# Two attention layers with mixture-of-experts over image and text tokens

A Trainium2 kernel in raw Bass, and a series of changes to it. Each change is traced through the code, then its result is given.

The kernel joins 36 image tokens and 32 text tokens for each of 16 batches into 1088 tokens, held in `h` as nine tiles of up to 128 rows. Two rounds of `attention(l)` normalise the tiles, transpose them, form scores, take a softmax with its row maximum and add the projected result back; a top-2 choice of 16 experts runs between the rounds and a smaller 8-expert stage after them. Each engine has its own program: the matmul engine writes products and transposes to PSUM, the scalar and vector engines move them out and compute on them, the GPSIMD engine forms the reciprocal deviations, and the sync engine issues many of the DMAs. Counting semaphores such as `xn_done`, `turn_sb`, `h_sb` and `max_done` carry every order between engines, and the few PSUM banks are reused many times under those counts.

## The inputs

The reference program's inputs, by name, type and shape:

~~~text
x: float32 [16, 3, 96, 96]
txt: float32 [16, 32, 192]
L0_tok_W: float32 [192, 768]
L0_attn_norm_scale: float32 [192]
L0_attn_norm_bias: float32 [192]
L0_attn_W_attn: float32 [192, 576]
L0_attn_b_attn: float32 [576]
L0_attn_W_proj: float32 [192, 192]
L0_attn_b_proj: float32 [192]
L0_attn_sinks: float32 [12]
L0_attn_rezero: float32 [1]
L0_ffn_Wr: float32 [16, 192]
L0_ffn_W1: float32 [16, 192, 768]
L0_ffn_b1: float32 [16, 768]
L0_ffn_W2: float32 [16, 768, 192]
L0_ffn_b2: float32 [16, 192]
L1_attn_qkv_weight: float32 [576, 192]
L1_attn_qkv_bias: float32 [576]
L1_attn_proj_weight: float32 [192, 192]
L1_attn_proj_bias: float32 [192]
L1_ffn_enc_w: float32 [192, 64]
L1_ffn_enc_b: float32 [64]
L1_ffn_sw_w: float32 [64, 8]
L1_ffn_sw_b: float32 [8]
L1_ffn_w1: float32 [8, 192, 64]
L1_ffn_b1: float32 [8, 64]
L1_ffn_w2: float32 [8, 64, 192]
L1_ffn_b2: float32 [8, 192]
~~~

## The kernel

This version passes the check below. Parts that the changes do not touch are left out, as marked.

~~~python
from contextlib import ExitStack
import concourse.bass as bass
from concourse import mybir
ALU = mybir.AluOpType
ACT = mybir.ActivationFunctionType
F32 = mybir.dt.float32
BF16 = mybir.dt.bfloat16
U32 = mybir.dt.uint32
I32 = mybir.dt.int32
AX_X = mybir.AxisListType.X
P = 128
B = 16
NPATCH = 36
NTXT = 32
T = NPATCH + NTXT
C = 192
C1 = C - P
C2 = C // 2
HEADS = 12
HD = C // HEADS
SLOT = 32
NG = HEADS // 4
PF = 6
TOK = B * T
NT = -(-TOK // P)
TOKP = NT * P
LASTN = TOK - (NT - 1) * P
HALFB = B // 2
HALFC = HALFB * NPATCH
E0, F0 = 16, 768
E1, R1 = 8, 64
FC = F0 // P
RC = E1 * R1 // P
TOPK = 2
S = P
NBLK = (TOPK * TOK + E0 * (S - 1)) // S
NPICK = TOPK * NT
MAXB = -(-TOK // S)
ROUND = 12582912.0
EPS = 1e-5
MASKED = -1.0e30
UPS = [(0, 384), (384, 768), (768, TOK)]
TURNS = [("x", 0), ("x", 1), ("x", 2), ("x", 3), ("x", 4), ("x", 5), ("n", 0), ("x", 6), ("n", 1), ("x", 7), ("n", 2),
         ("x", 8), ("n", 3), ("n", 4), ("n", 5), ("n", 6), ("n", 7), ("n", 8)]
TURN_AT = {turn: pos for pos, turn in enumerate(TURNS)}
H_BANK = [3, 4, 6, 3, 4, 6, 6, 6, 6]
QK_BANK = {1: 5}
TURN_BANK = {("x", 1): 3, ("x", 2): 4, ("n", 8): 3}
def rows_of(i):
    return P if i < NT - 1 else LASTN
def cols_of(i):
    return slice(i * P, i * P + rows_of(i))
def batch_cols(b):
    return slice(b * T, (b + 1) * T)
def last_tile(b):
    return (b * T + T - 1) // P
# ... lines 57 to 65 left out
def fusion_kernel(nc, t, out):
    with ExitStack() as ctx:
        def sb(name, shape, dt=F32):
            return ctx.enter_context(nc.sbuf_tensor(name, shape, dt))
        def sem(name):
            return ctx.enter_context(nc.semaphore(name))
        bank = [ctx.enter_context(nc.psum_tensor(f"bank{i}", [P, 512], F32)) for i in range(4)]
        quad = ctx.enter_context(nc.psum_tensor("quad", [P, 4, 512], F32))
# ... lines 74 to 189 left out
        ln_rows = nc.dram_tensor("ln_rows", (TOK, C), F32, kind="Internal").ap()
        PADROW = TOPK * TOKP
        y_rows = nc.dram_tensor("y_rows", (PADROW + NBLK * S, C), F32, kind="Internal").ap()
# ... lines 193 to 212 left out
        QKV_IN, ATTN_IN, LATE_IN = 16 * len(qkv_consts), 16 * len(attn_consts), 16 * len(late_consts)
        POOL_FILLS, DVE_FILLS, CONSTS = 8, 8, 3
        LNS = [(0, 4), (4, NT - 1)]
        def tile_no(l, i):
            return NT * l + i + 1
        def batch_no(l, b):
            return B * l + b + 1
        def turn_no(l, turn):
            return len(TURNS) * l + TURN_AT[turn] + 1
        def blk(m, k):
            return 2 * m + k, k % 2, m + k // 2 + 1
        def positive(x):
            return not isinstance(x, int) or x > 0
        block = ctx.enter_context(nc.Block())
        @block.sync
        def _(sp):
# ... lines 229 to 237 left out
            for dst, src in qkv_consts:
                sp.dma_start(dst, src).then_inc(qkv_in, 16)
            for dst, src in attn_consts:
                sp.dma_start(dst, src).then_inc(attn_in, 16)
            for dst, src in late_consts:
                sp.dma_start(dst, src).then_inc(late_in, 16)
            for lo, hi in LNS:
                sp.wait_ge(nx_done, hi)
                sp.dma_start(ln_rows[lo * P:hi * P].rearrange("(i p) c -> p i c", p=P),
                             xn_all[:, lo:hi, :]).then_inc(ln_stored, 16)
            sp.wait_ge(nx_done, NT)
            sp.dma_start(ln_rows[(NT - 1) * P:TOK], xn_all[0:LASTN, NT - 1, :]).then_inc(ln_stored, 16)
            def expert_of(j):
                e = sp.value_load(expert_i[0:1, bass.ds(j, 1)], min_val=0, max_val=E0 - 1)
                return bass.ds(e, 1)
# ... lines 253 to 289 left out
            for i in range(NT):
                sp.wait_ge(f_done, i + 1)
                sp.dma_start(rows[cols_of(i)], h[0:rows_of(i), i, :]).then_inc(out_sent, 16)
            sp.wait_ge(out_sent, 16 * NT)
        @block.gpsimd
        def _(pool):
# ... lines 296 to 298 left out
            nc.gpsimd.memset(XT1[0:C1, TOK:TOKP], 0.0).then_inc(pool_filled, 1)
            nc.gpsimd.memset(encT[:, :], 1.0).then_inc(pool_filled, 1)
            nc.gpsimd.memset(minus1[:, :], -1.0).then_inc(pool_filled, 1)
            for p in range(2):
# ... lines 303 to 305 left out
            rs_count = [1]
            def rstd_of(phase, lo, hi):
                n, cols = rows_of(hi - 1), slice(lo, hi)
                v, y, w = (x[0:n, phase, cols] for x in (rs_v, rs_y, rs_t))
                pool.wait_ge(stats_done[phase % 2], tile_no(phase // 2, hi - 1))
                nc.gpsimd.tensor_scalar(v, mv[0:n, phase, cols, 1], EPS, None, ALU.add).then_inc(rs_step, 1)
                pool.wait_ge(rs_step, rs_count[0] + 1)
                nc.gpsimd.tensor_tensor(y, v, halfm[0:n, 0:hi - lo], ALU.pow).then_inc(rs_step, 1)
                pool.wait_ge(rs_step, rs_count[0] + 2)
                nc.gpsimd.tensor_tensor(w, v, y, ALU.mult).then_inc(rs_step, 1)
# ... lines 316 to 319 left out
                pool.wait_ge(rs_step, rs_count[0] + 5)
                nc.gpsimd.tensor_tensor(rstd[0:n, phase, cols], w, y, ALU.mult).then_inc(rstd_done[phase % 2], hi - lo)
                rs_count[0] += 5
            def rope_add(i):
                n = rows_of(i)
                pool.wait_ge(rope_mul, i + 1)
                if i >= 2:
                    pool.wait_ge(kT_ps, i - 1)
                nc.gpsimd.tensor_tensor(qks[0:n, i % 2, :, 0:HD], rope_a[0:n, :, :], rope_b[0:n, :, :],
                                        ALU.add).then_inc(qk_done, 1)
            def add_ln(i):
                n = rows_of(i)
                pool.wait_ge(nx_done, i + 1)
                nc.gpsimd.tensor_tensor(h[0:n, i, :], h[0:n, i, :], xn_all[0:n, i, :], ALU.add).then_inc(hadd_done, 1)
            def attention(l):
                rstd_of(2 * l, 0, 1)
                rstd_of(2 * l, 1, 3)
                if l == 0:
                    pool.wait_ge(dve_filled, DVE_FILLS)
                    rope_add(0)
                    rope_add(1)
                rstd_of(2 * l, 3, 4)
                for b in range(B):
                    if b % 2 == 1:
                        if l == 0 and (b + 3) // 2 < NT:
                            rope_add((b + 3) // 2)
                        if (b + 1) // 2 + 3 < NT:
                            rstd_of(2 * l, (b + 1) // 2 + 3, (b + 1) // 2 + 4)
                        if l == 0 and b >= 5:
                            add_ln((b - 5) // 2)
                    elif b >= 4:
                        rstd_of(2 * l + 1, (b - 4) // 2, (b - 4) // 2 + 1)
                for i in range(6, NT):
                    rstd_of(2 * l + 1, i, i + 1)
                if l == 0:
                    for i in range(6, NT):
                        add_ln(i)
            pool.wait_ge(txt_in, 32)
            for dst, src in ((XT0, txt0), (XT1, txt1)):
                k = src.shape[0]
                nc.gpsimd.tensor_copy(dst[0:k, 0:TOK].rearrange("c (b t) -> c b t", t=T)[:, :, NPATCH:T],
                                      src[:, :].rearrange("c (b t) -> c b t", t=NTXT)).then_inc(txt_set, 1)
            pool.wait_ge(attn_in, ATTN_IN)
            nc.gpsimd.tensor_copy(kT[:, :, :, T], sinkcol[:, :].unsqueeze(2).to_broadcast([P, NG, B])).then_inc(consts_set, 1)
# ... lines 364 to 372 left out
            def take_waits():
                nc.gpsimd.tensor_tensor(tick[:, :], tokn[0:1, 0:1], tokn[0:1, 0:1], ALU.add)
# ... lines 375 to 410 left out
        def _(act):
            def keep_turn(l, turn):
                kind, i = turn
                n, src = rows_of(i), bank[TURN_BANK.get(turn, 0)]
                act.wait_ge(turn_ps, turn_no(l, turn))
                if l == 0 and kind == "x":
                    nc.scalar.activation(XT0[:, cols_of(i)], src[:, 0:n], ACT.Identity, bias=ln0[:, 1:2], scale=ln0[:, 0:1])
                    nc.scalar.activation(XT1[0:C1, cols_of(i)], src[0:C1, P:P + n], ACT.Identity, bias=ln1[:, 1:2],
                                         scale=ln1[:, 0:1]).then_inc(turn_sb, 1)
                else:
                    nc.scalar.copy(XT0[:, cols_of(i)], src[:, 0:n])
                    nc.scalar.copy(XT1[0:C1, cols_of(i)], src[0:C1, P:P + n]).then_inc(turn_sb, 1)
            def keep_code(g):
                lo, hi = UPS[g]
                act.wait_ge(enc_ps, g + 1)
                nc.scalar.copy(encT[0:R1, lo:hi], bank[5 + g][0:R1, 0:hi - lo]).then_inc(enc_sb, 1)
            def keep_h(tiles):
                for i in tiles:
                    act.wait_ge(hT_ps, i + 1)
                    nc.scalar.copy(h[0:rows_of(i), i, :], bank[H_BANK[i]][0:rows_of(i), 0:C]).then_inc(h_sb, 1)
            def attention(l):
                KW = T + 1 if l == 0 else T
                def keep_v(b):
                    act.wait_ge(v_ps, batch_no(l, b))
                    if batch_no(l, b) > 3:
                        act.wait_ge(pv_ps, batch_no(l, b) - 3)
                    nc.scalar.copy(vz[0:T, b % 3, :, 0:HD], bank[2][0:T, 0:C].rearrange("p (h d) -> p h d", d=HD)).then_inc(v_sb, 1)
                def keep_qk(i):
                    n = rows_of(i)
                    act.wait_ge(qT_ps, tile_no(l, i))
                    nc.scalar.copy(qT[:, :, cols_of(i)],
                                   bank[2][:, 0:NG * P].rearrange("p (g n) -> p g n", g=NG)[:, :, 0:n]).then_inc(qT_sb, 1)
                    act.wait_ge(kT_ps, tile_no(l, i))
                    src = bank[1][:, 0:NG * P].rearrange("p (g n) -> p g n", g=NG)
                    for b, t0, r0, n in pieces(i):
                        ins = nc.scalar.copy(kT[:, :, b, t0:t0 + n], src[:, :, r0:r0 + n])
                    ins.then_inc(kT_sb, 1)
                def exp(b):
                    act.wait_ge(sT_ps, batch_no(l, b))
                    if batch_no(l, b) > 2:
                        act.wait_ge(pv_ps, batch_no(l, b) - 2)
                    nc.scalar.activation(pT[0:KW, b % 2, :, :, :].rearrange("p j g q -> p j (g q)"), quad[0:KW, :, 0:NG * T],
                                         ACT.Exp, scale=0.25).then_inc(exp_done, 1)
                def keep_pv(b):
                    act.wait_ge(pv_ps, batch_no(l, b))
                    if batch_no(l, b) > 2:
                        act.wait_ge(pvT_ps, batch_no(l, b) - 2)
                    nc.scalar.copy(pvs[:, b % 2, :, :].rearrange("p g q -> p (g q)"), bank[3][:, 0:NG * T]).then_inc(pvs_sb, 1)
                def keep_o(b):
                    act.wait_ge(oT_ps, batch_no(l, b))
                    nc.scalar.copy(oT[0:C2, :, batch_cols(b)],
                                   bank[3][0:C2, 0:2 * T].rearrange("p (k q) -> p k q", k=2)).then_inc(oT_sb, 1)
                if l == 0:
                    keep_h(range(0, 3))
                    act.wait_ge(qkv_in, QKV_IN)
                keep_turn(l, ("x", 0))
                if l == 0:
                    keep_h(range(3, 5))
                keep_v(0)
                keep_turn(l, ("x", 1))
                keep_turn(l, ("x", 2))
                if l == 0:
                    keep_h(range(5, NT))
                keep_qk(0)
                for b in range(B):
                    if b + 1 < B:
                        keep_v(b + 1)
                    if b >= 1:
                        keep_pv(b - 1)
                    if b % 2 == 0 and b // 2 + 1 < NT:
                        keep_qk(b // 2 + 1)
                    exp(b)
                    if b >= 1:
                        keep_o(b - 1)
                    if b % 2 == 1 and (b + 1) // 2 + 2 < NT:
                        keep_turn(l, ("x", (b + 1) // 2 + 2))
                    if b % 2 == 0 and b >= 6:
                        keep_turn(l, ("n", (b - 6) // 2))
                keep_turn(l, ("n", 5))
                keep_pv(B - 1)
                if l:
                    keep_code(0)
                keep_turn(l, ("n", 6))
                keep_o(B - 1)
                if l:
                    keep_code(1)
                keep_turn(l, ("n", 7))
                keep_turn(l, ("n", 8))
            act.wait_ge(pool_filled, POOL_FILLS)
            nc.scalar.activation(warm[:, :], ones16[0:1, 0:1], ACT.Exp)
            act.wait_ge(front_ps, 2)
            cols = lambda x: x[:, 0:HALFC].rearrange("c (b t) -> c b t", t=NPATCH)
            tokens = lambda x: x[:, HALFB * T:TOK].rearrange("c (b t) -> c b t", t=T)[:, :, 0:NPATCH]
            nc.scalar.copy(tokens(XT0[:, :]), cols(bank[1][:, :]))
            nc.scalar.copy(tokens(XT1[0:C1, :]), cols(bank[2][C1:P, :])).then_inc(front_sb1, 1)
            act.wait_ge(dve_filled, DVE_FILLS)
            attention(0)
            act.wait_ge(route_step, 2)
            nc.scalar.activation(r1[:, :, :], r1[:, :, :], ACT.Exp).then_inc(route_exp, 1)
            def keep_block(m, k):
                j, p, u = blk(m, k)
                act.wait_ge(xg_ps, j + 1)
                if positive(j - 1):
                    act.wait_ge(hid_ps, 2 * (j - 1))
                nc.scalar.copy(xs0[p][:, :], bank[0][:, 0:S]).then_inc(xs_sb, 1)
                nc.scalar.copy(xs1[p][0:C1, :], bank[0][0:C1, S:2 * S]).then_inc(xs_sb, 1)
            def gelu_block(m, k):
                j, p, u = blk(m, k)
                if positive(j - 1):
                    act.wait_ge(blk_ps, j - 1)
                act.wait_ge(hid_ps, 2 * j + 1)
                nc.scalar.activation(columns[:, p * F0:p * F0 + 4 * S], bank[1 + 2 * p][:, 0:4 * S],
                                     ACT.Gelu).then_inc(hid_sb, 1)
                act.wait_ge(hid_ps, 2 * j + 2)
                nc.scalar.activation(columns[:, p * F0 + 4 * S:(p + 1) * F0], bank[2 + 2 * p][:, 0:2 * S],
                                     ACT.Gelu).then_inc(hid_sb, 1)
            keep_block(0, 0)
            keep_block(0, 1)
            gelu_block(0, 0)
            for k in range(1, 3):
                keep_block(0, k + 1)
                gelu_block(0, k)
            with act.Fori(1, NBLK // 2 - 1) as m:
                for k in range(1, 3):
                    keep_block(m, k + 1)
                    gelu_block(m, k)
            gelu_block(NBLK // 2 - 1, 1)
            nc.scalar.activation(warm[:, :], ones16[0:1, 0:1], ACT.Exp)
            attention(1)
            keep_code(2)
            act.wait_ge(r1_step, 3)
            nc.scalar.activation(r3[:, :, 0:E1], r1[:, :, 0:E1], ACT.Exp).then_inc(r1_exp, 1)
            for g in range(3):
                act.wait_ge(oneT_ps, g + 1)
                span = slice(g * 3 * P, (g + 1) * 3 * P)
                nc.scalar.activation(oneM16[:, span], bank[5 + g][0:E1, 0:3 * P], ACT.Identity,
                                     bias=minus1[:, 0:1]).then_inc(oneM_sb, 1)
                nc.scalar.copy(oneT[:, span], bank[5 + g][0:E1, 0:3 * P]).then_inc(oneT_sb, 1)
            for g, (lo, hi) in enumerate(UPS):
                for c in range(RC):
                    act.wait_ge(up_ps, g * RC + c + 1)
                    nc.scalar.activation(gm[:, c, lo:hi], bank[4 * (g % 2) + c][:, 0:hi - lo], ACT.Gelu).then_inc(gm_sb, 1)
        @block.vector
        def _(dve):
            def row_stats(phase, i):
                n, kind, k = rows_of(i), phase % 2, tile_no(phase // 2, i)
                if k > 1:
                    dve.wait_ge(stats_done[kind], k - 1)
                nc.vector.bn_stats(stats[0:n, kind, :], h[0:n, i, :]).then_inc(bn_done[kind], 1)
                dve.wait_ge(bn_done[kind], k)
                nc.vector.bn_aggr(mv[0:n, phase, i, :], stats[0:n, kind, :]).then_inc(stats_done[kind], 1)
            def normalise(phase, i, signal):
                n = rows_of(i)
                dve.wait_ge(stats_done[phase % 2], tile_no(phase // 2, i))
                dve.wait_ge(rstd_done[phase % 2], tile_no(phase // 2, i))
                nc.vector.tensor_scalar(xn_all[0:n, i, :], h[0:n, i, :], mv[0:n, phase, i, 0:1], rstd[0:n, phase, i:i + 1],
                                        ALU.subtract, ALU.mult).then_inc(signal, 1)
            def attention(l):
                KW = T + 1 if l == 0 else T
                def first_norm(i):
                    if l:
                        dve.wait_ge(turn_ps, turn_no(0, ("n", i)))
                        dve.wait_ge(ln_stored, 16 * (len(LNS) + 1))
                    normalise(2 * l, i, xn_done)
                def second_norm(i):
                    dve.wait_ge(turn_ps, turn_no(l, ("x", i)))
                    normalise(2 * l + 1, i, nx_done)
                def add_picks(i):
                    n = rows_of(i)
                    dve.wait_ge(hadd_done, i + 1)
                    dve.wait_ge(picks_in[i], 16 * TOPK)
                    for k in range(TOPK):
                        nc.vector.scalar_tensor_tensor(h[0:n, i, :], yk[k][0:n, i, :], gates[0:n, k, i:i + 1], h[0:n, i, :],
                                                       ALU.mult, ALU.add).then_inc(moe_add, 1)
                        dve.wait_ge(moe_add, TOPK * i + k + 1)
                def arrive(i):
                    if l:
                        add_picks(i)
                    else:
                        dve.wait_ge(h_sb, i + 1)
                    row_stats(2 * l, i)
                def rope(i):
                    n = rows_of(i)
                    dve.wait_ge(qk_ps, tile_no(l, i))
                    src = bank[QK_BANK.get(i, 1)][0:n, 0:2 * C]
                    x = src.rearrange("p (h d) -> p h d", d=HD)
                    if l == 1:
                        dve.wait_ge(kT_ps, tile_no(1, i) - 2)
                        nc.vector.tensor_copy(qks[0:n, i % 2, :, 0:HD], x).then_inc(qk_done, 1)
                        return
                    if i:
                        dve.wait_ge(qk_done, i)
                    nc.vector.tensor_tensor(rope_a[0:n, :, :], x, rope_in[0:n, i, 0, :].unsqueeze(1)
                                            .to_broadcast([n, 2 * HEADS, HD]), ALU.mult)
                    pairs = src.rearrange("p (h i two) -> p h i two", i=HD // 2, two=2)
                    nc.vector.tensor_tensor(
                        rope_b[0:n, :, :].rearrange("p h (i two) -> p h i two", two=2), pairs[:, :, :, ::-1],
                        rope_in[0:n, i, 1, :].rearrange("p (i two) -> p i two", two=2).unsqueeze(1)
                        .to_broadcast([n, 2 * HEADS, HD // 2, 2]), ALU.mult).then_inc(rope_mul, 1)
                def row_max(b):
                    dve.wait_ge(s_ps, batch_no(l, b))
                    if batch_no(l, b) > 2:
                        dve.wait_ge(m_ps, batch_no(l, b) - 2)
                    raw = quad[0:T, :, 0:NG * KW].rearrange("p j (g k) -> p j g k", k=KW)
                    nc.vector.tensor_reduce(mslot[:, b % 2, :, :, HD].rearrange("p g j -> p j g"), raw, AX_X,
                                            ALU.max).then_inc(max_done, 1)
                def put_max(b):
                    dve.wait_ge(m_ps, batch_no(l, b))
                    if batch_no(l, b) > 2:
                        dve.wait_ge(sT_ps, batch_no(l, b) - 2)
                    dve.wait_ge(qT_sb, tile_no(l, last_tile(b)))
                    nc.vector.tensor_tensor(q2[:, b % 2, :, :], bank[4][:, 0:NG * T].rearrange("p (g q) -> p g q", g=NG),
                                            qT[:, :, batch_cols(b)], ALU.add).then_inc(q2_done, 1)
                def divide(b):
                    dve.wait_ge(pvT_ps, batch_no(l, b))
                    x = bank[3][0:T, 0:NG * P].rearrange("p (h d) -> p h d", d=SLOT)
                    nc.vector.reciprocal(rden[:, b % 2, :], x[:, :, HD]).then_inc(rden_done, 1)
                    dve.wait_ge(rden_done, batch_no(l, b))
                    if batch_no(l, b) > 2:
                        dve.wait_ge(oT_ps, batch_no(l, b) - 2)
                    nc.vector.tensor_tensor(o[:, b % 2, :].rearrange("p (h d) -> p h d", d=HD), x[:, :, 0:HD],
                                            rden[:, b % 2, :].unsqueeze(2).to_broadcast([T, HEADS, HD]),
                                            ALU.mult).then_inc(o_done, 1)
                def residual(i):
                    n = rows_of(i)
                    y = bank[1 if i == NT - 1 else 2]
                    y = y[0:n, 0:C] if i == NT - 1 else y[0:n, C:2 * C]
                    dve.wait_ge(y_ps, tile_no(l, i))
                    if l == 0:
                        nc.vector.scalar_tensor_tensor(h[0:n, i, :], y, rezero[0:n, 0:1], h[0:n, i, :], ALU.mult,
                                                       ALU.add).then_inc(h_done, 1)
                    else:
                        nc.vector.tensor_tensor(h[0:n, i, :], y, h[0:n, i, :], ALU.add).then_inc(h_done, 1)
                    dve.wait_ge(h_done, tile_no(l, i))
                    row_stats(2 * l + 1, i)
                arrive(0)
                arrive(1)
                first_norm(0)
                arrive(2)
                if l == 0:
                    dve.wait_ge(attn_in, ATTN_IN)
                    nc.vector.tensor_copy(ident16[:, :], ident[0:T, 0:T]).then_inc(consts_set, 1)
                    nc.vector.tensor_copy(mask16[:, :], mask_in[:, :]).then_inc(consts_set, 1)
                first_norm(1)
                first_norm(2)
                rope(0)
                rope(1)
                arrive(3)
                for b in range(B):
                    if b % 2 == 0 and b >= 4:
                        residual((b - 4) // 2)
                    row_max(b)
# ... lines 663 to 665 left out
                    if b % 2 == 1:
# ... lines 667 to 670 left out
                        if (b + 1) // 2 + 3 < NT:
                            arrive((b + 1) // 2 + 3)
                    elif b // 2 + 3 < NT:
                        first_norm(b // 2 + 3)
# ... lines 675 to 686 left out
            dve.wait_ge(dve_filled, 5)
            nc.vector.memset(qks[:, :, 0:HEADS, HD + 1], 4.0).then_inc(dve_filled, 1)
            nc.vector.memset(qks[:, :, HEADS:2 * HEADS, HD], -1.0).then_inc(dve_filled, 1)
            nc.vector.memset(vz[:, :, :, HD], 1.0).then_inc(dve_filled, 1)
            dve.wait_ge(front_ps, 1)
            cols = lambda x: x[:, 0:HALFC].rearrange("c (b t) -> c b t", t=NPATCH)
# ... lines 693 to 700 left out
            nexp = iota[:, 0:E0].unsqueeze(1).to_broadcast([P, NT, E0])
            nc.vector.tensor_reduce(rs[0][:, :], logit0, AX_X, ALU.max).then_inc(route_step, 1)
            dve.wait_ge(route_step, 1)
            nc.vector.tensor_tensor(r1[:, :, :], logit0, bc(rs[0][:, :], E0), ALU.subtract).then_inc(route_step, 1)
            dve.wait_ge(route_exp, 1)
            nc.vector.tensor_reduce(rs[1][:, :], r1[:, :, :], AX_X, ALU.add).then_inc(route_step, 1)
            dve.wait_ge(route_step, 3)
            nc.vector.reciprocal(rs[2][:, :], rs[1][:, :]).then_inc(route_step, 1)
            dve.wait_ge(route_step, 4)
            nc.vector.tensor_tensor(r1[:, :, :], r1[:, :, :], bc(rs[2][:, :], E0), ALU.mult).then_inc(route_step, 1)
            for k in range(TOPK):
                best = gates[:, k, :]
                dve.wait_ge(route_step, 5 + k)
                nc.vector.tensor_reduce(best, r1[:, :, :], AX_X, ALU.max).then_inc(pick_done, 1)
                dve.wait_ge(pick_done, 6 * k + 1)
                nc.vector.tensor_tensor(r2[:, :, :], r1[:, :, :], bc(best, E0), ALU.is_lt).then_inc(pick_done, 1)
                dve.wait_ge(pick_done, 6 * k + 2)
                nc.vector.scalar_tensor_tensor(r3[:, :, :], r2[:, :, :], float(E0), nexp, ALU.mult, ALU.add).then_inc(pick_done, 1)
                dve.wait_ge(pick_done, 6 * k + 3)
                nc.vector.tensor_reduce(rs[1][:, :], r3[:, :, :], AX_X, ALU.min).then_inc(pick_done, 1)
                dve.wait_ge(pick_done, 6 * k + 4)
                nc.vector.tensor_tensor(pick[k][:, :, :], nexp, bc(rs[1][:, :], E0), ALU.is_equal).then_inc(pick_done, 1)
                dve.wait_ge(pick_done, 6 * k + 5)
                if k == 0:
                    nc.vector.scalar_tensor_tensor(r1[:, :, :], pick[0][:, :, :], -2.0, r1[:, :, :], ALU.mult, ALU.add) \
                        .then_inc(route_step, 1)
                    dve.wait_ge(route_step, 6)
                nc.vector.memset(pick[k][LASTN:P, NT - 1, :], 0.0).then_inc(pick_done, 1)
                dve.wait_ge(pick_done, 6 * k + 6)
            steps = [0]
            def link(ins):
                steps[0] += 1
                ins.then_inc(sort_step, 1)
                dve.wait_ge(sort_step, steps[0])
            tt, ts, stt = nc.vector.tensor_tensor, nc.vector.tensor_scalar, nc.vector.scalar_tensor_tensor
            tt(picks16[:, :, :], pick[0][:, :, :], pick[1][:, :, :], ALU.add).then_inc(pick_done, 1)
            dve.wait_ge(count_ps, 1)
            link(nc.vector.tensor_reduce(picked[:, :], bank[1][:, 0:NT * E0].rearrange("p (b e) -> p e b", e=E0),
                                         AX_X, ALU.add))
            link(ts(limits[:, :], iota[:, 0:MAXB], float(S), None, ALU.mult))
            link(tt(over[:, :, :], picked[:, :].unsqueeze(2).to_broadcast([P, E0, MAXB]),
                    limits[:, :].unsqueeze(1).to_broadcast([P, E0, MAXB]), ALU.is_gt))
            link(nc.vector.tensor_reduce(nblk[:, :], over[:, :, :], AX_X, ALU.add))
            src, dst = nblk, blk_a
            for d in (1, 2, 4, 8):
                nc.vector.tensor_copy(dst[:, 0:d], src[:, 0:d]).then_inc(sort_step, 1)
                steps[0] += 1
                link(tt(dst[:, d:E0], src[:, d:E0], src[:, 0:E0 - d], ALU.add))
                src, dst = dst, (blk_b if dst is blk_a else blk_a)
            blk_end = src
            link(tt(passed[:, :, :], blk_end[0:1, :].unsqueeze(1).to_broadcast([1, NBLK, E0]),
                    iota[0:1, 0:NBLK].unsqueeze(2).to_broadcast([1, NBLK, E0]), ALU.is_le))
# ... lines 753 to 782 left out
            def finish_block(m, k):
                j, p, u = blk(m, k)
                if positive(u - 1):
                    dve.wait_ge(y_out[p], 16 * (u - 1))
                dve.wait_ge(w2_in[p], 32 * u)
                dve.wait_ge(blk_ps, j + 1)
                nc.vector.tensor_tensor(ys[p][:, :], bank[5 + p][:, 0:C], b2a[p][:, :], ALU.add).then_inc(ys_done, 1)
# ... lines 790 to 798 left out
            nexp1 = iota[:, 0:E1].unsqueeze(1).to_broadcast([P, NT, E1])
            nc.vector.tensor_reduce(rs[0][:, :], logit1, AX_X, ALU.max).then_inc(r1_step, 1)
            dve.wait_ge(r1_step, 1)
            nc.vector.tensor_tensor(a2, logit1, bc(rs[0][:, :], E1), ALU.is_lt).then_inc(r1_step, 1)
# ... lines 803 to 820 left out
        def _(pe):
            mm = nc.tensor.matmul
            def product(dst, pairs, last):
                for i, (lhsT, rhs) in enumerate(pairs):
                    ins = mm(dst, lhsT, rhs, start=(i == 0), stop=(i == len(pairs) - 1))
                if last is not None:
                    ins.then_inc(last, 1)
            def keep_warm(n, spare):
                for _ in range(n):
                    mm(bank[spare][:, 0:512], zeros[:, 0:P], zeros[:, :], start=True, stop=True)
            def turn(l, which):
                kind, i = which
                n, dst = rows_of(i), bank[TURN_BANK.get(which, 0)]
                if kind == "x":
                    pe.wait_ge(xn_done, tile_no(l, i))
                else:
                    pe.wait_ge(nx_done, tile_no(l, i))
                if l or TURN_AT[which] > 2:
                    pe.wait_ge(turn_sb, turn_no(l, which) - (1 if TURN_AT[which] > 2 else TURN_AT[which] + 1))
                if l == 0 and which in (("x", 1), ("x", 2)):
                    pe.wait_ge(h_sb, 5)
                nc.tensor.transpose(dst[:, 0:n], xn_all[0:n, i, 0:P], ident[0:n, 0:n])
                nc.tensor.transpose(dst[0:C1, P:P + n], xn_all[0:n, i, P:C], ident[0:n, 0:n]).then_inc(turn_ps, 1)
            def turn_h(tiles):
                for i in tiles:
                    n, dst = rows_of(i), bank[H_BANK[i]]
                    if i == 4:
                        pe.wait_ge(front_sb1, 1)
                    if H_BANK[i] in H_BANK[:i]:
                        pe.wait_ge(h_sb, max(k for k in range(i) if H_BANK[k] == H_BANK[i]) + 1)
                    nc.tensor.transpose(dst[0:n, 0:P], XT0[:, cols_of(i)], ident[:, :])
                    nc.tensor.transpose(dst[0:n, P:C], XT1[0:C1, cols_of(i)], ident[0:C1, 0:C1]).then_inc(hT_ps, 1)
            def attention(l, fill):
                KW = T + 1 if l == 0 else T
                def qk_product(i):
                    n = rows_of(i)
                    pe.wait_ge(turn_sb, turn_no(l, ("x", i)))
                    if tile_no(l, i) > 1 and i not in QK_BANK:
                        pe.wait_ge(kT_sb, tile_no(l, i) - 1)
                    product(bank[QK_BANK.get(i, 1)][0:n, 0:2 * C], [(XT0[:, cols_of(i)], qkv_w0[l][:, 0:2 * C]),
                                                    (XT1[:, cols_of(i)], qkv_w1[l][:, 0:2 * C])], qk_ps)
                def v_product(b):
                    pe.wait_ge(turn_sb, turn_no(l, ("x", last_tile(b))))
                    if batch_no(l, b) > 1:
                        pe.wait_ge(v_sb, batch_no(l, b) - 1)
                        pe.wait_ge(qT_sb, tile_no(l, min(b // 2, NT - 1)) if b else tile_no(l, 0) - 1)
                    if b >= 5:
                        pe.wait_ge(h_done, tile_no(l, (b - 5) // 2))
                    cols = batch_cols(b)
                    product(bank[2][0:T, 0:C], [(XT0[:, cols], qkv_w0[l][:, 2 * C:]), (XT1[:, cols], qkv_w1[l][:, 2 * C:])], v_ps)
                def turn_qk(i, last_v):
                    n = rows_of(i)
                    pe.wait_ge(qk_done, tile_no(l, i))
                    pe.wait_ge(v_sb, batch_no(l, last_v))
                    if i >= 3:
                        pe.wait_ge(h_done, tile_no(l, i - 3))
                    for part, dst, signal in ((0, bank[2], qT_ps), (NG, bank[1], kT_ps)):
                        for g in range(NG):
                            ins = nc.tensor.transpose(dst[:, g * P:g * P + n],
                                                      qks[0:n, i % 2, 4 * (part + g):4 * (part + g) + 4, :]
                                                      .rearrange("p h d -> p (h d)"), ident[0:n, 0:n])
                        ins.then_inc(signal, 1)
                def scores(b):
# ... lines 884 to 887 left out
                    else:
                        pe.wait_ge(turn_sb, turn_no(l, ("x", 2)))
                        if l == 0:
                            pe.wait_ge(h_sb, NT)
                            pe.wait_ge(consts_set, CONSTS)
                            pe.wait_ge(rope_mul, 2)
# ... lines 894 to 905 left out
                def turn_max(b):
                    pe.wait_ge(max_done, batch_no(l, b))
                    for g in range(NG):
                        ins = nc.tensor.transpose(bank[4][:, g * T:(g + 1) * T],
                                                  mslot[:, b % 2, g, :, :].rearrange("p j d -> p (j d)"), ident[0:T, 0:T])
                    ins.then_inc(m_ps, 1)
                def mask_T(j):
                    mm(quad[0:KW, j, 0:NG * T].rearrange("p (g q) -> p g q", g=NG), mask16[:, 0:KW],
                       ident16[:, :].unsqueeze(1).to_broadcast([T, NG, T]), start=True, stop=False, skip_group_check=True)
                def scores_T(b):
                    if l == 0:
                        for j in range(1, 4):
                            mask_T(j)
                    pe.wait_ge(q2_done, batch_no(l, b))
                    if l == 0:
                        mask_T(0)
                    for g in range(NG):
                        for j in range(4):
                            at = slice(SLOT * j, SLOT * j + SLOT)
                            ins = mm(quad[0:KW, j, g * T:(g + 1) * T], kT[at, g, b, 0:KW], q2[at, b % 2, g, :],
                                     start=(l == 1), stop=True, skip_group_check=True)
                    ins.then_inc(sT_ps, 1)
# ... lines 928 to 937 left out
                def turn_pv(b):
                    pe.wait_ge(pvs_sb, batch_no(l, b))
                    for g in range(NG):
                        ins = nc.tensor.transpose(bank[3][0:T, g * P:(g + 1) * P], pvs[:, b % 2, g, :], ident[:, :])
                    ins.then_inc(pvT_ps, 1)
                def turn_o(b):
                    pe.wait_ge(o_done, batch_no(l, b))
                    for k in range(2):
                        ins = nc.tensor.transpose(bank[3][0:C2, k * T:(k + 1) * T], o[:, b % 2, k * C2:(k + 1) * C2],
                                                  ident[0:T, 0:T])
                    ins.then_inc(oT_ps, 1)
# ... lines 949 to 962 left out
                if l == 0:
                    turn_h(range(0, 3))
                    keep_warm(9, 7)
                    pe.wait_ge(qkv_in, QKV_IN)
                turn(l, ("x", 0))
                if l == 0:
                    turn_h(range(3, 5))
                keep_warm(2, 7)
                qk_product(0)
                v_product(0)
# ... lines 973 to 975 left out
                if l == 0:
                    turn_h(range(5, NT))
                else:
                    keep_warm(1, 7)
                turn_qk(0, 0)
                keep_warm(4, 7)
                for b in range(B):
                    scores(b)
                    if b + 1 < B:
                        v_product(b + 1)
                    if b:
                        weighted(b - 1)
                    if b % 2 == 0 and b // 2 + 1 < NT:
                        turn_qk(b // 2 + 1, min(b + 1, B - 1))
                    turn_max(b)
                    keep_warm(1, 7)
                    if b:
                        turn_pv(b - 1)
                    scores_T(b)
                    if b:
                        turn_o(b - 1)
                    if b % 2 == 0:
                        if b // 2 + 2 < NT:
                            qk_product(b // 2 + 2)
                        if b >= 6:
                            turn(l, ("n", (b - 6) // 2))
                    else:
                        if b >= 3:
                            project((b - 3) // 2, min(b + 1, B - 1))
# ... lines 1005 to 1039 left out
            def route0(tiles):
                pe.wait_ge(late_in, LATE_IN)
                for i in tiles:
                    pe.wait_ge(turn_sb, turn_no(0, ("n", i)))
                    cols = slice(i * P, (i + 1) * P)
                    product(bank[4][:, i * E0:(i + 1) * E0],
                            [(XT0[:, cols], router0[:, :]), (XT1[0:C1, cols], router1[:, :])], log_ps)
            attention(0, [lambda: route0(range(0, 4)), lambda: route0(range(4, 6)), lambda: None, lambda: route0(range(6, 7))])
            route0(range(7, NT))
            pe.wait_ge(pick_done, 13)
            pe.wait_ge(tri_set, 1)
            picks = picks16[:, :, :].rearrange("p b e -> p (b e)")
# ... lines 1052 to 1067 left out
            def turn_block(m, k):
                j, p, u = blk(m, k)
                pe.wait_ge(x_in[p], 16 * u)
                if positive(j):
                    pe.wait_ge(xs_sb, 2 * j)
                nc.tensor.transpose(bank[0][:, 0:S], xg[p][:, 0:P], ident[:, :])
                nc.tensor.transpose(bank[0][0:C1, S:2 * S], xg[p][:, P:C], ident[:, :]).then_inc(xg_ps, 1)
# ... lines 1075 to 1085 left out
            def down_block(m, k):
                j, p, u = blk(m, k)
                pe.wait_ge(w2_in[p], 32 * u)
                pe.wait_ge(hid_sb, 2 * j + 2)
                if positive(j - 1):
                    pe.wait_ge(ys_done, j - 1)
                product(bank[5 + p][:, 0:C], [(hb[p][:, c, :], w2a[p][:, c, :]) for c in range(FC)], blk_ps)
# ... lines 1093 to 1109 left out
            def encode(g):
                lo, hi = UPS[g]
                pe.wait_ge(turn_sb, turn_no(1, ("n", 3 * g + 2)))
                product(bank[5 + g][0:R1, 0:hi - lo], [(enc_w0[:, :], XT0[:, lo:hi]), (enc_w1[:, :], XT1[:, lo:hi])], enc_ps)
            def route1(g):
                pe.wait_ge(enc_sb, g + 1)
                for i in range(3 * g, 3 * g + 3):
                    product(bank[4][:, i * E1:(i + 1) * E1], [(encT[:, i * P:(i + 1) * P], sw_w[:, :])], log1_ps)
# ... lines 1118 to 1125 left out
            def choose(g):
                lo, hi = UPS[g]
                pe.wait_ge(oneM_sb, g + 1)
                for c in range(RC):
                    mm(bank[4 * (g % 2) + c][:, 0:hi - lo], sel16[:, c * P:(c + 1) * P], oneM16[:, lo:hi], start=False,
                       stop=True, skip_group_check=True).then_inc(up_ps, 1)
            def middle_up():
                route1(1)
                keep_warm(3, 7)
                pe.wait_ge(h_done, 2 * NT)
                up(0, (1, 2))
# ... lines 1137 to 1165 left out
def _layout(inputs):
# ... lines 1167 to 1171 left out
    def with_bias(w, b):
        return f(np.concatenate([w, b.reshape(1, -1)]))
    def split_bias(w, b):
        out = np.zeros((2, C2 + 1, C), np.float32)
        out[0, 0:C2], out[1, 0:C2], out[0, C2] = w[0:C2], w[C2:C], b
        return out
# ... lines 1178 to 1206 left out
    d["mask"] = f(np.tile(mask, (1, NG)))
# ... lines 1208 to 1210 left out
    d["tokn"] = f(np.tile(np.arange(1, P + 1, dtype=np.float32).reshape(P, 1) * here, (1, TOPK)))
    d["idxn"] = f(np.arange(NPICK, dtype=np.float32).reshape(1, -1) * np.tile(here, (1, TOPK)))
# ... lines 1213 to 1218 left out
def kernel(**inputs):
# ... lines 1220 to 1225 left out
    for name, a in data.items():
        arrays[f"in_{name}_dram"] = a
        aps[name] = nc.dram_tensor(f"in_{name}_dram", a.shape, _mybir.dt.from_np(a.dtype), kind="ExternalInput").ap()
    out = nc.dram_tensor("out_0_dram", (B, T, C), F32, kind="ExternalOutput").ap()
# ... lines 1230 to 1233 left out
~~~

## The check

Each version is built for the chip and then run in the instruction-level simulator with its race detector on. The run must end, and the outputs must be finite and agree with the reference within bounds. A version can fail by a data race (a PSUM bank conflict among them), a semaphore race, a deadlock, NaN or inf, wrong values, a read of memory that it has not written, or a refusal by the build. The simulator fills memory that was never written with NaN and refuses most reads of bytes that still belong to an earlier tile.

## Change 1, to the kernel above

~~~diff
--- before.py
+++ after.py
@@ -537,7 +537,9 @@
             gelu_block(NBLK // 2 - 1, 1)
             nc.scalar.activation(warm[:, :], ones16[0:1, 0:1], ACT.Exp)
             attention(1)
-            keep_code(2)
+            for g, (lo, hi) in enumerate(UPS):
+                act.wait_ge(enc_ps, g + 1)
+                nc.scalar.copy(encT[0:R1, lo:hi], bank[5 + g][0:R1, 0:hi - lo]).then_inc(enc_sb, 1)
             act.wait_ge(r1_step, 3)
             nc.scalar.activation(r3[:, :, 0:E1], r1[:, :, 0:E1], ACT.Exp).then_inc(r1_exp, 1)
             for g in range(3):
@@ -592,8 +594,7 @@
                 def rope(i):
                     n = rows_of(i)
                     dve.wait_ge(qk_ps, tile_no(l, i))
-                    src = bank[QK_BANK.get(i, 1)][0:n, 0:2 * C]
-                    x = src.rearrange("p (h d) -> p h d", d=HD)
+                    x = bank[1][0:n, 0:2 * C].rearrange("p (h d) -> p h d", d=HD)
                     if l == 1:
                         dve.wait_ge(kT_ps, tile_no(1, i) - 2)
                         nc.vector.tensor_copy(qks[0:n, i % 2, :, 0:HD], x).then_inc(qk_done, 1)
@@ -602,7 +603,7 @@
                         dve.wait_ge(qk_done, i)
                     nc.vector.tensor_tensor(rope_a[0:n, :, :], x, rope_in[0:n, i, 0, :].unsqueeze(1)
                                             .to_broadcast([n, 2 * HEADS, HD]), ALU.mult)
-                    pairs = src.rearrange("p (h i two) -> p h i two", i=HD // 2, two=2)
+                    pairs = bank[1][0:n, 0:2 * C].rearrange("p (h i two) -> p h i two", i=HD // 2, two=2)
                     nc.vector.tensor_tensor(
                         rope_b[0:n, :, :].rearrange("p h (i two) -> p h i two", two=2), pairs[:, :, :, ::-1],
                         rope_in[0:n, i, 1, :].rearrange("p (i two) -> p i two", two=2).unsqueeze(1)
@@ -647,6 +648,9 @@
                 arrive(1)
                 first_norm(0)
                 arrive(2)
+                first_norm(1)
+                arrive(3)
+                first_norm(2)
                 if l == 0:
                     dve.wait_ge(attn_in, ATTN_IN)
                     nc.vector.tensor_copy(ident16[:, :], ident[0:T, 0:T]).then_inc(consts_set, 1)
~~~

The change makes `rope` always read `bank[1]`, adds calls of `first_norm(1)`, `arrive(3)` and `first_norm(2)` ahead of the existing ones, and replaces `keep_code(2)` with a loop over all of `UPS`. Two things are to be checked: whether `rope(1)` reads the bank that `qk_product(1)` writes, and whether each count of `xn_done` and `stats_done` still stands for the tile its waiters expect.

`QK_BANK = {1: 5}` and the destination `bank[QK_BANK.get(i, 1)]` send the product of `qk_product(1)` to `bank[5]`. `rope(1)` now takes `x` and `pairs` from `bank[1]`, so it reads another product. That is a fault, yet `rope(1)` stands behind the normalisations on the vector queue.

`xn_done` reaches 3 through `first_norm(0)`, `first_norm(1)` and `first_norm(2)`; then the last two run again. The matmul engine's `turn` for `("x", 1)` waits for `xn_done` of 2, which the first `first_norm(1)` gives, and transposes `xn_all[0:n, 1, ...]`. The second `first_norm(1)` writes that same tile and waits only for `stats_done` and `rstd_done` of 2, both long met. The vector engine's `arrive(3)` waited for `h_sb` of 4, while those transposes stand behind `pe.wait_ge(h_sb, 5)`.

So nothing orders the second write of `xn_all` after the read: a data race. The rewritten values are equal, so the write itself would not harm the numbers. The `bank[1]` read would, and the counts could: the repeated calls raise `xn_done` to 5 before `first_norm(3)` and `stats_done` to 5 before tile 4. All of these take effect later.

Verdict: it fails with a data race.

Result: the version failed with a data race.

~~~text
RaceCondition: Single-core race (core 0)
WRITE(xn_all) without proper synchronization with prior op READ(xn_all) which is PE instruction #62, but this WRITE is only synchronized with PE instructions through #53.
Prior Instruction I-2949 :  PE Matmult wait:S[h_sb]>=5 out=[dt.float32@bank3_set:[[512, 128], [1, 128]]] in=[dt.float32@ident_set:[[128, 128], [1, 128]], dt.float32@xn_all_set+192:[[1728, 128], [1, 128]]] start_tensor_calc=True stop_tensor_calc=True is_transpose=True tile_size=(128, 128) tile_position=(0, 0) 
[cut]
~~~

## Change 2, to the kernel above

~~~diff
--- before.py
+++ after.py
@@ -988,7 +988,6 @@
                     if b % 2 == 0 and b // 2 + 1 < NT:
                         turn_qk(b // 2 + 1, min(b + 1, B - 1))
                     turn_max(b)
-                    keep_warm(1, 7)
                     if b:
                         turn_pv(b - 1)
                     scores_T(b)
~~~

The change removes the `keep_warm(1, 7)` call between `turn_max(b)` and `turn_pv(b - 1)` in the batch loop of the matmul engine's `attention`. Two things are to be checked: whether no instruction reads or counts what that matmul wrote to `bank[7]`, and whether semaphores alone order `mask_T`'s writes to `quad` after `row_max`'s reads.

`keep_warm` issues `mm(bank[spare][:, 0:512], zeros[:, 0:P], zeros[:, :], start=True, stop=True)` with no `then_inc`, so no semaphore count changes. `bank[7]` is part of `quad`. After the removed call, `scores_T(b)` writes `quad[0:KW, j, ...]` for `j` 0 to 3 and three `g`, which is columns 0 to 203. At `l == 0` each bank begins with `mask_T`, which has `start=True`; at `l == 1` every product has it. The Trainium skill's PSUM page says that such a matmul clears the written bits and overwrites, so the old zeros enter no sum. `exp` reads `quad[0:KW, :, 0:NG * T]`, exactly that region. `row_max(0)` has read `quad` before the first removed call, so its scores never came from it.

`row_max(b)` raises `max_done` once per batch, and `turn_max(b)` begins with `pe.wait_ge(max_done, batch_no(l, b))`, counts 1 to 32. The matmul engine passes that wait before it reaches `scores_T(b)`, so `mask_T(1)` to `mask_T(3)` follow the reads. `mask_T(0)` also follows `pe.wait_ge(q2_done, batch_no(l, b))`. The order rests on semaphores, and both places hold.

Verdict: it passes the check.

Result: the version passed the check.

## Change 3, to the kernel above

~~~diff
--- before.py
+++ after.py
@@ -460,17 +460,9 @@
                     act.wait_ge(oT_ps, batch_no(l, b))
                     nc.scalar.copy(oT[0:C2, :, batch_cols(b)],
                                    bank[3][0:C2, 0:2 * T].rearrange("p (k q) -> p k q", k=2)).then_inc(oT_sb, 1)
-                if l == 0:
-                    keep_h(range(0, 3))
-                    act.wait_ge(qkv_in, QKV_IN)
-                keep_turn(l, ("x", 0))
-                if l == 0:
-                    keep_h(range(3, 5))
+                for i in range(3):
+                    keep_turn(l, ("x", i))
                 keep_v(0)
-                keep_turn(l, ("x", 1))
-                keep_turn(l, ("x", 2))
-                if l == 0:
-                    keep_h(range(5, NT))
                 keep_qk(0)
                 for b in range(B):
                     if b + 1 < B:
@@ -488,12 +480,8 @@
                         keep_turn(l, ("n", (b - 6) // 2))
                 keep_turn(l, ("n", 5))
                 keep_pv(B - 1)
-                if l:
-                    keep_code(0)
                 keep_turn(l, ("n", 6))
                 keep_o(B - 1)
-                if l:
-                    keep_code(1)
                 keep_turn(l, ("n", 7))
                 keep_turn(l, ("n", 8))
             act.wait_ge(pool_filled, POOL_FILLS)
@@ -503,6 +491,10 @@
             tokens = lambda x: x[:, HALFB * T:TOK].rearrange("c (b t) -> c b t", t=T)[:, :, 0:NPATCH]
             nc.scalar.copy(tokens(XT0[:, :]), cols(bank[1][:, :]))
             nc.scalar.copy(tokens(XT1[0:C1, :]), cols(bank[2][C1:P, :])).then_inc(front_sb1, 1)
+            for i in range(NT):
+                act.wait_ge(hT_ps, i + 1)
+                nc.scalar.copy(h[0:rows_of(i), i, :], bank[3 + i % 5][0:rows_of(i), 0:C]).then_inc(h_sb, 1)
+            act.wait_ge(qkv_in, QKV_IN)
             act.wait_ge(dve_filled, DVE_FILLS)
             attention(0)
             act.wait_ge(route_step, 2)
~~~

The change moves all copies into `h` ahead of `attention(0)`, reading `bank[3 + i % 5]`, groups the first three `keep_turn` calls, and drops `keep_code(0)` and `keep_code(1)`. Two things are to be checked: whether each copy reads the bank that `turn_h` wrote through `H_BANK`, and whether `hT_ps` can reach `NT` before the scalar engine first raises `turn_sb`.

`turn_h` writes tile `i` to `bank[H_BANK[i]]`, with `H_BANK = [3, 4, 6, 3, 4, 6, 6, 6, 6]`. The new loop reads `bank[3 + i % 5]`, which gives 3, 4, 5, 6, 7, 3, 4, 5, 6. Tiles 0 and 1 agree; tile 2 was put in `bank[6]` and is read from `bank[5]`. The four single banks and the four of `quad` fill PSUM's eight, so `bank[5]` lies in `quad`. Its first printed writer, `qk_product(1)`, waits for `turn_sb` of 2, and `keep_turn` raises that inside `attention(0)`, behind this loop on the scalar queue. Tile 2's copy needs only `hT_ps` of 3, which `turn_h(range(0, 3))` gives, so it reads this part of `quad` before it is written.

The counts close a circle as well. `turn_h` brings `hT_ps` to 5, then `qk_product(0)` waits for `turn_sb` of 1. The scalar engine cannot raise it until its loop sees `hT_ps` of 6, and `turn_h(range(5, NT))` stands behind `qk_product(0)`. Without `keep_code(0)` and `keep_code(1)`, `enc_sb` also stops at 0 while `route1(0)` needs 1. Tile 2's unwritten read is met before either.

Verdict: it reads memory that it has not written, or goes out of bounds.

Result: the version read memory that it had not written, or went out of bounds.

~~~text
RuntimeError: Attempt to read data for psum tensor quad (id: 5) accessed memory that's uninitialized
~~~

## Change 4, on top of change 2

~~~diff
--- before.py
+++ after.py
@@ -837,8 +837,6 @@
                     pe.wait_ge(nx_done, tile_no(l, i))
                 if l or TURN_AT[which] > 2:
                     pe.wait_ge(turn_sb, turn_no(l, which) - (1 if TURN_AT[which] > 2 else TURN_AT[which] + 1))
-                if l == 0 and which in (("x", 1), ("x", 2)):
-                    pe.wait_ge(h_sb, 5)
                 nc.tensor.transpose(dst[:, 0:n], xn_all[0:n, i, 0:P], ident[0:n, 0:n])
                 nc.tensor.transpose(dst[0:C1, P:P + n], xn_all[0:n, i, P:C], ident[0:n, 0:n]).then_inc(turn_ps, 1)
             def turn_h(tiles):
~~~

The change removes from `turn` the wait for `h_sb` to reach 5 before the first layer's transposes of `("x", 1)` and `("x", 2)`. Two things are to be checked: whether the remaining waits order `keep_h`'s read of tile 3 in `bank[3]` before the `("x", 1)` transposes, and whether they order its read of tile 4 in `bank[4]` before the `("x", 2)` transposes.

`TURN_BANK` sends the `("x", 1)` transposes to `bank[3]`, and `H_BANK[3]` is 3, so `keep_h` reads tile 3 from that bank and raises `h_sb` to 4. `TURN_AT` of `("x", 1)` is 1, so at `l == 0` the `turn_sb` line is skipped and `turn` waits only for `xn_done` of 2. That comes from `first_norm(1)`, which follows `arrive(2)` and so proves `h_sb` of 3. `qk_product(0)` and `v_product(0)` ask for `turn_sb` of 1, raised by `keep_turn(l, ("x", 0))`, which the scalar engine issues ahead of `keep_h(range(3, 5))`. Neither count covers the fourth copy, so the transposes can write `bank[3]` while the scalar engine still reads it.

For `("x", 2)`, `turn` waits for `xn_done` of 3, from `first_norm(2)`. That stands ahead of `arrive(3)` and again proves only `h_sb` of 3, while tile 4's copy from `bank[4]` is the fifth. The waits in `turn` give no order here either, but `("x", 1)` comes first in `TURNS`.

The Trainium skill's PSUM page says that two engines in one bank and quadrant collide, with wrong data read. The unordered accesses to `bank[3]` are a race.

Verdict: it fails with a data race.

Result: the version failed with a data race.

~~~text
PsumBankConflict: PSUM bank conflict (core 0): PE WRITE(bank3) and the earlier Activation READ(bank3) both use PSUM bank 3, partitions 0-31, and nothing orders them: the earlier instruction is Activation instruction #9 and engine PE is only synchronized with Activation instructions through #8. Two engines may not access one 2048-byte PSUM bank within the same 32-partition quadrant at the same time, reads included and whether or not their bytes overlap (here partitions 0-127 on Activation and 0-127 on PE): the bank is one single-ported RAM per partition and the hardware does not arbitrate. On trn2 the NEFF runs to completion and NRT reports TRAINIUM_NC_ERROR_TYPE_PSUM_COLLISION (NRT_EXEC_COMPLETED_WITH_ERR, code 1004), a colliding read can return corrupted data and a colliding Activation or DVE write is mostly dropped; measured for every pairing of a PE write, an Activation read or write and a DVE read or write in one block, clean across quadrants and across banks. Order the two with a semaphore wait, or put them on different banks. (neuron-cc's scheduler fences such pairs, in a pass concourse does not run; Tile serializes the accesses to each PSUM bank.)
[cut]
~~~
